# A change to a kernel

A Trainium2 kernel in raw Bass. Each change is traced through the code before it is run; then its result is given, and at the end why.

## The inputs

From the reference program:

~~~python
kernel_name = 'mk_xattn_ffn_d2_seqx_r8_b511b6'
~~~

The reference program's inputs, by name, type and shape:

~~~text
x: float32 [4, 256, 128]
ctx_1024: float32 [4, 512, 128]
mask_BxSxS2_bf1: bool [4, 256, 512]
mask_Bx1xSxS2_ik1: int32 [4, 1, 256, 512]
L0_xattn_Wq: float32 [128, 128]
L0_xattn_Wkv: float32 [128, 256]
L0_xattn_Wo: float32 [128, 128]
L0_ffn_W_r: float32 [128, 128]
L0_ffn_W_k: float32 [128, 128]
L0_ffn_W_v: float32 [128, 128]
L0_ffn_mu_r: float32 [128]
L0_ffn_mu_k: float32 [128]
L1_xattn_wQ_w: float32 [128, 128]
L1_xattn_wQ_b: float32 [128]
L1_xattn_wK_w: float32 [128, 128]
L1_xattn_wK_b: float32 [128]
L1_xattn_wV_w: float32 [128, 128]
L1_xattn_wV_b: float32 [128]
L1_xattn_wO_w: float32 [128, 128]
L1_xattn_wO_b: float32 [128]
L1_ffn_router_w: float32 [8, 128]
L1_ffn_gate_w: float32 [8, 352, 128]
L1_ffn_up_w: float32 [8, 352, 128]
L1_ffn_down_w: float32 [8, 128, 352]
~~~

## The kernel

This version passes the check below. Parts that the changes do not touch are left out, as marked.

~~~python
import concourse.bass as bass
from concourse import mybir
from contextlib import ExitStack
F32 = mybir.dt.float32
BF16 = mybir.dt.bfloat16
I32 = mybir.dt.int32
U32 = mybir.dt.uint32
ALU = mybir.AluOpType
ACT = mybir.ActivationFunctionType
AX_X = mybir.AxisListType.X
P = 128
B, SQ, SK, D = 4, 256, 512, 128
QT, KT = SQ // P, SK // P
TILES = B * QT
TOK = B * SQ
# ... lines 16 to 19 left out
GH = 4
GROUPS = H1 // GH
UNITS = B * GROUPS
MROWS = 2 * GH
R = MROWS + ROWS
E, I = 8, 352
ITILES = [(0, 128), (128, 128), (256, 96)]
HALF = P // 2
PHASE_BATCHES = (range(B // 2), range(B // 2, B))
PHASE_TOK = tuple(SQ * len(bs) for bs in PHASE_BATCHES)
# ... lines 30 to 37 left out
BIG = float(2 ** 32)
# ... lines 39 to 58 left out
N0 = B * H0 * QT
# ... lines 60 to 67 left out
def beside0(offsets, extra):
    out = {u: list(extra.get(u, ())) for u in range(SLOTS)}
    for name, at in offsets.items():
        for b in range(AHEAD if at < 0 else 0, B):
# ... lines 72 to 152 left out
def build(nc, x_d, ctxT_d, m0_d, m1_d, m1k_d, w_d, moe_d, c_d, sel_d, out_d):
    scrK = nc.dram_tensor("k_parts_dram", (B, SPLIT, P, SK), BF16, kind="Internal").ap()
    scrQ = nc.dram_tensor("q_parts_dram", (B, SPLIT, P, SQ), BF16, kind="Internal").ap()
    bins_d = [nc.dram_tensor(f"binned{ph}_dram", (n, ROW), F32, kind="Internal").ap() for ph, n in enumerate(BINS_ROWS)]
    with ExitStack() as ctx:
        def sb(name, shape, dt=F32):
            return ctx.enter_context(nc.sbuf_tensor(name, shape, dt))[:]
        def sem(name):
            return ctx.enter_context(nc.semaphore(name))
        ps = ctx.enter_context(nc.psum_tensor("banks", [P, 8, 512], F32))[:]
        PLACES = {f"S{k}": ps[:, k, :] for k in range(4)} | {f"T{k}": ps[:, 4 + k, :] for k in range(2)}
        PLACES |= {"A": ps[:, 6, :], "M": ps[:, 7, :]}
        k_raw = sb("k_region", [P, 16384])
        q_raw = sb("q_region", [P, 8192])
        p_raw = sb("p_region", [P, 8192])
# ... lines 168 to 174 stand in the diff
        lnT = sb("normed_T", [P, TOK])
        w = sb("weights", [P, WTOT])
        cst = sb("constants", [P, CTOT])
        identB = sb("ident_bf", [P, P], BF16)
        onesB = sb("ones_bf", [P, P], BF16)
        triB = sb("tri_bf", [P, P], BF16)
        binsB = sb("bins_bf", [P, QT * E], BF16)
        mixed = sb("mixed_weights", [P, 4, P])
        ln2T = sb("normed2_T", [P, SQ + 1])
        kact = sb("key_act", [P, SQ])
        gate = sb("gate", [P, QT, D])
        fq = sb("some_key", [P, 2, SQ], BF16)
        ln3T = sb("normed3_T", [P, SQ])
        q_rest = sb("q_split_rest", [P, SQ])
        q_parts = sb("q_split_parts", [P, SPLIT, SQ], BF16)
        stats = sb("ln_stats", [P, TILES, 6])
        mv = sb("ln_mean_var", [P, TILES, 2])
        rstd = sb("ln_rstd", [P, TILES])
        veps = sb("ln_var_eps", [P, TILES])
        mhalf = sb("minus_half", [P, TILES])
        omu = sb("one_minus_mu", [P, 2])
        mn0 = sb("min0", [P, N0])
        den0 = sb("sum0", [P, N0])
        rd0 = sb("inv_sum0", [P, N0])
        mx1 = sb("max1", [P, 2, QT, GH])
        nm1 = sb("neg_max1_parts", [P, 2, QT, 2, GH], BF16)
        rden = sb("inv_sum1", [P, 2, QT, GH])
# ... lines 202 to 210 left out
        kst = k_raw.bitcast(BF16)
        qst = q_raw.bitcast(BF16)
        q0T = q_raw[:, 0:1024]
        m0u = q_raw[:, 1024:2048].bitcast(m0_d.dtype)
        v0 = q_raw[:, 2048:4096].rearrange("p (t c) -> p t c", t=B * KT)
# ... lines 216 to 218 left out
        m1i = k_raw[:, 8192:12288].bitcast(I32).rearrange("p (t k) -> p t k", t=TILES)
        m1ki = k_raw[:, 12288:16384].bitcast(I32).rearrange("p (b t k) -> p b t k", b=B, t=KT)
        pr0 = p_raw[:, 0:4096].rearrange("p (r k) -> p r k", r=8)
        pt0 = p_raw[:, 4096:8192].rearrange("p (r h t q) -> p r h t q", r=2, h=H0, t=KT)
        pt = p_raw.rearrange("p (r j t q) -> p r j t q", r=2, j=GH, t=KT)
        otok = c_raw[:, 0:1024].rearrange("p (t c) -> p t c", t=TILES)
        osb = c_raw[:, 1024:1536].rearrange("p (r q) -> p r q", r=2)
        blank = c_raw[:, 1536:1536 + ROW]
        n3T = m0b.bitcast(F32)[:, 0:1024]
        rt = m0b.bitcast(F32)[:, 1024:2048]
        moe_w = k_raw[:, 0:E * EXPERT]
        stage = k_raw[:, E * EXPERT:(E + STAGES) * EXPERT].rearrange("p (r n) -> p r n", r=STAGES)
        gin = q_raw[:, 0:STEPS * ROW].rearrange("p (s c) -> p s c", s=STEPS)
        ginT = q_raw[:, 4112:4368].rearrange("p (r q) -> p r q", r=2)
        hT = q_raw[:, 4368:5136].rearrange("p (r q) -> p r q", r=2)
        eg = q_raw[:, 5136:5840].rearrange("p (r q) -> p r q", r=2)
        hh = q_raw[:, 5840:6544].rearrange("p (r q) -> p r q", r=2)
        yo = q_raw[:, 6544:6544 + YBUFS * D].rearrange("p (r q) -> p r q", r=YBUFS)
        te = lambda c, b: rt[:, c + 16 * b:c + 16 * (b + 1)].rearrange("p (t e) -> p t e", e=E)
        hotB = rt[:, 320:352].bitcast(BF16)
        slot_u = rt[:, 640:648].bitcast(U32)
        experts = [rt[0:1, c:c + 2 * n].bitcast(I32) for c, n in zip((848, 868), PHASE_STEPS)]
# ... lines 241 to 248 stand in the diff
        const_bf, tri_set, ones_set, mix_done, row0_set = sem("const_bf"), sem("tri_set"), sem("ones_set"), sem("mix_done"), sem("row0_set")
        ln0_done, ln2_done, ln3_done, ln4_done = sem("ln0_done"), sem("ln2_done"), sem("ln3_done"), sem("ln4_done")
# ... lines 251 to 263 stand in the diff
        nm_hi, rd_done = sem("neg_max1_high"), sem("inv_sum1_done")
        sq_ready, sq_used = sem("score_q_ready"), sem("score_q_used")
        negmax1, max_rows = sem("negmax1"), sem("max_rows")
        st_ready, exp1 = sem("score_k_ready"), sem("exp1")
        moe_w_in, blank_set, ids_set = sem("moe_w_in"), sem("blank_set"), sem("ids_set")
        bins_blank = [sem(f"bins_blank{ph}") for ph in range(2)]
        staged = [sem(f"staged{r}") for r in range(STAGES)]
        onehot_done, slot_done, experts_done = sem("onehot_done"), sem("slot_done"), sem("experts_done")
        rows_done = sem("rows_done")
        scattered = sem("scattered")
        gin_in = [sem(f"gin_in{s}") for s in range(STEPS)]
        gT_ready, gT_copied = sem("gT_ready"), sem("gT_copied")
        gu_ready, eg_done, silu_done, h_done = sem("gu_ready"), sem("eg_done"), sem("silu_done"), sem("h_done")
        hT_ready, hT_copied, y_ready, y_copied = sem("hT_ready"), sem("hT_copied"), sem("y_ready"), sem("y_copied")
        out_done = [sem(f"out_done{r}") for r in range(YBUFS)]
# ... lines 279 to 281 left out
        def half(job):
            return bank(job)[:, 0:SQ]
# ... lines 284 to 291 left out
            ins.then_inc(full[JOBS[job][0]], 1)
        def emptied(ins, job):
            ins.then_inc(free[JOBS[job][0]], 1)
        def copied(eng, job):
            k, before = JOBS[job]
            eng.wait_ge(free[k], before + 1)
        def pipeline(step, first=-2, end=STEPS + 1):
            for s in range(first, end):
                step(s, s % 2, lambda n: 0 <= n < STEPS)
        @block.sync
# ... lines 302 to 309 stand in the diff
            context(0)
            for b in range(1, B):
                sp.dma_start(row[:, QT * b:QT * (b + 1), D:2 * D], rows_of(b)).then_inc(x_in[b], 16)
# ... lines 313 to 320 stand in the diff
                sp.wait_ge(k_split, b + 1)
# ... lines 322 to 329 stand in the diff
            def queries_out(b):
                sp.dma_start(q_raw[0:MROWS, b * 2048:(b + 1) * 2048].rearrange("p (u n) -> p u n", u=2),
                             sel_d[MROWS:2 * MROWS, :].unsqueeze(1).broadcast_to([MROWS, 2, 1024])).then_inc(q_in[b], 16)
                sp.wait_ge(q_split, b + 1)
                sp.dma_start(scrQ[b].rearrange("j p n -> p j n"), q_parts).then_inc(q_wr, 16)
                sp.wait_ge(q_wr, 16 * (b + 1))
                for i in range(SPLIT):
# ... lines 337 to 361 stand in the diff
            sp.wait_ge(m1k_conv, B)
            keys_back(3)
            queries_out(2)
            queries_out(3)
            sp.wait_ge(st_ready, 2 * GROUPS * GH)
            sp.dma_start(moe_w[:, 0:7 * EXPERT], moe_d[:, 0:7 * EXPERT]).then_inc(moe_w_in, 16)
            sp.wait_ge(st_ready, 3 * GROUPS * GH)
            sp.dma_start(moe_w[:, 7 * EXPERT:], moe_d[:, 7 * EXPERT:]).then_inc(moe_w_in, 16)
            second = {}
            def whose(ph, steps):
                lo = PHASE_STEPS[ph] + steps[0] - PHASE_AT[ph]
                _, r = nc.values_load_multi_w_load_instructions(experts[ph][:, lo:lo + len(steps)], engines=[sp.engine], min_val=0,
                                                                max_val=E - 1,
                                                                skip_runtime_bounds_check_because="the table is clamped to it")
                for k, s in enumerate(steps):
                    second[s] = r[k]
            def weights_in(s):
                if s >= STAGES:
                    sp.wait_ge(y_ready, s - STAGES + 1)
                sp.dma_start(stage[:, s % STAGES, :], moe_d[:, bass.ds(second[s] * EXPERT, EXPERT)]).then_inc(staged[s % STAGES], 16)
            sp.wait_ge(experts_done, 1)
# ... lines 383 to 386 left out
            sp.wait_ge(st_ready, UNITS * GH)
            for s in range(STAGES_SOONER, PHASE_STEPS[0]):
                weights_in(s)
            sp.wait_ge(experts_done, 2)
            whose(1, range(PHASE_AT[1], STEPS))
            for s in range(PHASE_AT[1], STEPS):
                if s == PHASE_AT[1] + 2:
                    sp.wait_ge(gin_in[s - 1], 16)
                weights_in(s)
            for r in range(YBUFS):
                sp.wait_ge(out_done[r], 16 * len(range(r, STEPS, YBUFS)))
        @block.gpsimd
        def _(pool):
            g = nc.gpsimd
            def inverse_root(what, b):
                pool.wait_ge(var_ready, NORM[what, b])
                ts = slice(QT * b, QT * (b + 1))
                g.tensor_tensor(rstd[:, ts], veps[:, ts], mhalf[:, ts], ALU.pow).then_inc(rstd_ready, 1)
                kind = {"s2": "n2", "s3": "n3", "s4": "n4"}.get(what)
                if (kind, b) in SCALED_BY_POOL:
                    pool.wait_ge(rstd_ready, NORM[what, b])
                    for t in range(QT * b, QT * (b + 1)):
                        last = g.tensor_scalar(ln(t), x(t), mv[:, t, 0:1], rstd[:, t:t + 1], ALU.subtract, ALU.mult)
# ... lines 410 to 416 stand in the diff
                copied(pool, f"K{b}")
                if b >= 2:
                    pool.wait_ge(k_wr, 16 * (b - 1))
                g.tensor_copy(p[:, 0, :], f).then_inc(k_part, 1)
                pool.wait_ge(k_part, 3 * b + 1)
                g.tensor_tensor(f, f, p[:, 0, :], ALU.subtract).then_inc(k_part, 1)
                pool.wait_ge(k_part, 3 * b + 2)
                g.tensor_copy(p[:, 1, :], f).then_inc(k_part, 1)
                pool.wait_ge(k_part, 3 * b + 3)
                g.tensor_tensor(p[:, 2, :], f, p[:, 1, :], ALU.subtract).then_inc(k_split, 1)
            def output_bias(b):
# ... lines 428 to 430 left out
                g.tensor_tensor(xs, xs, W("bO").unsqueeze(1).broadcast_to([P, QT, D]), ALU.add).then_inc(xb_done, 1)
# ... lines 432 to 438 left out
            g.tensor_copy(identB, ident).then_inc(const_bf, 1)
# ... lines 440 to 463 left out
            copied(pool, f"V{B - 1}")
            g.memset(blank[:, 0:2 * D], 0.0).then_inc(blank_set, 1)
            g.memset(blank[:, 2 * D:ROW].bitcast(I32), NO_TOKEN).then_inc(blank_set, 1)
            def scatter(b):
# ... lines 468 to 470 left out
                for t in range(QT * b, QT * (b + 1)):
                    g.indirect_dma_start(bins_d[phase_of(b)], bass.IndirectOffsetOnAxis(ap=slot_u[:, t:t + 1], axis=0),
                                         row[:, t, :], None).then_inc(scattered, 16)
            def rows_in(s):
# ... lines 475 to 477 left out
                g.indirect_dma_start(gin[:, s, :], None, bins_d[ph], bass.IndirectOffsetOnAxis(ap=row_at[:, s:s + 1], axis=0))\
                    .then_inc(gin_in[s], 16)
            def max_rows_to_heads(u):
                copied(pool, f"X{u}")
                first = u * GH * SQ
                src = qst[0:MROWS, first:first + SQ].unsqueeze(1).broadcast_to([MROWS, GH - 1, SQ])
                dst = qst[0:MROWS, first + SQ:first + GH * SQ].rearrange("p (j q) -> p j q", j=GH - 1)
# ... lines 485 to 504 left out
            def step(s, par, there):
# ... lines 506 to 509 left out
                        inverse_root(kind, b)
                    if kind == "pos":
                        scatter(b)
                if there(s - 1):
                    pool.wait_ge(gin_in[s - 1], 16)
                    pool.wait_ge(y_copied, s)
                    g.indirect_dma_start(out_d, bass.IndirectOffsetOnAxis(ap=gin[:, s - 1, 2 * D:ROW].bitcast(U32), axis=0),
                                         yo[:, (s - 1) % YBUFS, :], None, bounds_check=TOK - 1, oob_is_err=False)\
                        .then_inc(out_done[(s - 1) % YBUFS], 16)
            pipeline(step)
        @block.scalar
# ... lines 521 to 527 stand in the diff
                job = f"{kind}{b}"
                if kind == "lnT":
                    arrived(act, job)
                    emptied(a.activation(lnT[:, tokens(b)], half(job), ACT.Copy), job)
                if kind == "q":
                    arrived(act, job)
                    emptied(a.activation(q0T[:, tokens(b)], half(job), ACT.Copy, scale=-float(D0) ** -0.5), job)
                if kind == "k0_":
                    arrived(act, job)
                    emptied(a.activation(k0T[:, b * SK:(b + 1) * SK], bank(job), ACT.Copy), job)
                if kind == "v0_":
                    arrived(act, job)
                    emptied(a.activation(v0[:, b * KT:(b + 1) * KT, :], bank(job).rearrange("p (t c) -> p t c", t=KT), ACT.Copy), job)
# ... lines 541 to 545 left out
                if kind == "l2T":
                    arrived(act, job)
                    act.wait_ge(row0_set, 1)
                    emptied(a.activation(ln2T[:, 1:SQ + 1], half(job), ACT.Copy), job)
                if kind == "PV":
                    arrived(act, job)
                    emptied(a.activation(lnT[:, tokens(b)], half(job), ACT.Copy), job)
                if kind == "kk":
                    arrived(act, job)
                    if b >= 1:
                        arrived(act, f"vv{b - 1}")
                    emptied(a.activation(kact, half(job), ACT.Relu), job)
                if kind == "rr":
                    arrived(act, job)
                    emptied(a.activation(gate, half(job).rearrange("p (t c) -> p t c", t=QT), ACT.Tanh, scale=0.5), job)
                if kind == "l3T":
                    arrived(act, job)
                    emptied(a.activation(ln3T, half(job), ACT.Copy), job)
                if kind == "oT":
                    arrived(act, job)
                    emptied(a.activation(lnT[:, tokens(b)], half(job), ACT.Copy), job)
# ... lines 567 to 573 stand in the diff
                a.activation(pr0[:, u % 8, :], pr0[:, u % 8, :], ACT.Exp, bias=mn0[:, u:u + 1], scale=-1.0,
                             accum_out=den0[:, u:u + 1]).then_inc(exp0, 1)
            def weights0_by_key(u):
                b, q, h = u // 4, u // 2 % 2, u % 2
                arrived(act, f"T{u}")
                if b >= 2:
                    arrived(act, f"PV{b - 2}")
                emptied(a.activation(pt0[:, b % 2, h, :, q * P:(q + 1) * P], bank(f"T{u}").rearrange("p (t q) -> p t q", t=KT),
                                     ACT.Copy), f"T{u}")
            for kind in ("lnT", "k0_", "q"):
                beside(kind, 0)
# ... lines 585 to 594 left out
            def minus_max_rows(u):
                arrived(act, f"X{u}")
                src = half(f"X{u}")[:, 0:P].bitcast(BF16)[0:MROWS, :]
                emptied(a.activation(qst[0:MROWS, u * GH * SQ:u * GH * SQ + SQ], src, ACT.Copy), f"X{u}")
            def copy_out(u):
                arrived(act, f"W{u}")
                if u >= 2:
                    arrived(act, f"O{u - 2}")
                emptied(a.activation(osb[:, u % 2, :], half(f"W{u}"), ACT.Copy), f"W{u}")
            def exps(u, j):
                n = 4 * u + j
                act.wait_ge(st_ready, n + 1)
                if j == 0 and u >= 2:
                    arrived(act, f"W{u - 2}")
                c = 2 * (j % 2)
                a.activation(pt[:, u % 2, j, :, :].rearrange("p (c t) q -> p c (t q)", c=2), ps[:, c:c + 2, :],
                             ACT.Exp, scale=float(D1) ** -0.5).then_inc(exp1, 1)
# ... lines 612 to 621 stand in the diff
                    act.wait_ge(h_done, n - 1)
                a.activation(eg[:, n % 2, :], ps[:, 4 - 2 * (n % 2), 0:I], ACT.Tanh, scale=0.5).then_inc(eg_done, 1)
            def turned_rows(n):
                act.wait_ge(gT_ready, n + 1)
                if n >= 2:
                    act.wait_ge(gu_ready, n - 1)
                a.activation(ginT[:, n % 2, :], ps[:, 0 if n else 4, 0:P], ACT.Copy).then_inc(gT_copied, 1)
            def turned_h(n):
                act.wait_ge(hT_ready, n + 1)
                if n >= 2:
                    act.wait_ge(y_ready, n - 1)
                for k, (c, rows) in enumerate(ITILES):
                    last = a.activation(hT[0:rows, n % 2, k * P:(k + 1) * P], ps[0:rows, 1, k * P:(k + 1) * P], ACT.Copy, scale=0.5)
# ... lines 635 to 647 left out
            for u in range(UNITS):
                for j in range(GH):
                    if (u, j) in BINS_FILLED_AT:
                        ph = BINS_FILLED_AT[u, j]
                        act.wait_ge(blank_set, 2)
                        act.dma_start(bins_d[ph].rearrange("(s p) c -> p s c", p=P),
                                      blank.unsqueeze(1).broadcast_to([P, BINS_ROWS[ph] // P, ROW])).then_inc(bins_blank[ph], 16)
# ... lines 655 to 672 left out
        def _(dve):
# ... lines 674 to 687 left out
            def layer_scale(what, b, done):
                dve.wait_ge(rstd_ready, NORM[NORM_OF[what], b])
                for t in range(QT * b, QT * (b + 1)):
                    last = v.tensor_scalar(ln(t), x(t), mv[:, t, 0:1], rstd[:, t:t + 1], ALU.subtract, ALU.mult)
                last.then_inc(done, 1)
            def beside(kind, b):
# ... lines 694 to 700 left out
                if kind == "mix":
                    dve.wait_ge(w_in, 16)
                    chain(v.tensor_scalar(omu[:, :], w[:, WCOL["mu_r"][0]:WCOL["mu_r"][0] + 2], -1.0, 1.0, ALU.mult, ALU.add))
                    for n, (name, mu) in enumerate((("Wk", W("mu_k")), ("Wk", omu[:, 1:2]), ("Wr", W("mu_r")), ("Wr", omu[:, 0:1]))):
                        v.tensor_scalar(mixed[:, n, :], W(name), mu, None, ALU.mult).then_inc(mix_done, 1)
                if kind == "V":
                    arrived(dve, job)
                    emptied(v.tensor_tensor(v1[:, b * KT:(b + 1) * KT, :, 0:D1],
                                            bank(job).rearrange("p (t h d) -> p t h d", t=KT, h=H1),
                                            W("bV").rearrange("p (h d) -> p h d", h=H1).unsqueeze(1).broadcast_to([P, KT, H1, D1]),
                                            ALU.add), job)
                if kind == "wo":
# ... lines 713 to 715 left out
                    for h in range(H0):
                        for q in range(QT):
                            t, u = QT * b + q, 4 * b + 2 * q + h
                            at = (QT * q + h) * D
                            ins = v.scalar_tensor_tensor(x(t), bank(job)[:, at:at + D], rd0[:, u:u + 1], x(t), ALU.mult, ALU.add)
# ... lines 721 to 726 left out
                if kind == "k2":
                    copied(dve, f"kk{b}")
                    v.tensor_tensor(kact, kact, kact, ALU.mult).then_inc(kact_done, 1)
                if kind == "vv":
                    copied(dve, f"rr{b}")
                    arrived(dve, job)
                    ins = v.scalar_tensor_tensor(gate, gate, 1.0, half(job).rearrange("p (t c) -> p t c", t=QT), ALU.add, ALU.mult)
                    emptied(ins, job)
                if kind == "s3":
                    copied(dve, f"vv{b}")
                    xs = row[:, QT * b:QT * (b + 1), D:2 * D]
                    chain(v.scalar_tensor_tensor(xs, gate, 0.5, xs, ALU.mult, ALU.add))
                if kind in ("s2", "s3", "s4"):
                    layer_stats(ts).then_inc(var_ready, 1)
                if kind == "n3" and (kind, b) not in SCALED_BY_POOL:
                    layer_scale("n3", b, ln3_done)
                if kind == "c1":
                    dve.wait_ge(m1_in, 16)
                    v.tensor_scalar(m1b[:, ts[0]:ts[-1] + 1, :], m1i[:, ts[0]:ts[-1] + 1, :], 0.0, -BIG, ALU.is_equal, ALU.mult)\
# ... lines 746 to 752 stand in the diff
                    copied(dve, job)
                if kind == "Q":
                    arrived(dve, job)
                    ins = v.scalar_tensor_tensor(q_rest, half(job), W("bQ"), fq[:, b % 2, :], ALU.add, ALU.mult)
                    emptied(ins, job)
                    copied(dve, job)
                if kind == "parts":
                    if b >= 1:
                        dve.wait_ge(q_wr, 16 * b)
                    chain(v.tensor_copy(q_parts[:, 0, :], q_rest))
                    chain(v.tensor_tensor(q_rest, q_rest, q_parts[:, 0, :], ALU.subtract))
                    chain(v.tensor_copy(q_parts[:, 1, :], q_rest))
                    v.tensor_tensor(q_parts[:, 2, :], q_rest, q_parts[:, 1, :], ALU.subtract).then_inc(q_split, 1)
                if kind == "wO":
# ... lines 767 to 769 left out
                    ins = v.tensor_tensor(xs, xs, half(job).rearrange("p (t c) -> p t c", t=QT), ALU.add)
# ... lines 771 to 774 left out
                if kind == "lg" and b < B - 1:
# ... lines 776 to 791 left out
            def one_hot(b):
                direct = b == B - 1
# ... lines 794 to 799 left out
                for t in range(QT):
                    ins = v.scalar_tensor_tensor(rank[:, t, :], lgv[:, t, :], mxl[:, t:t + 1], C("rank8")[:, 0:E], ALU.is_equal, ALU.mult)
# ... lines 802 to 810 left out
                for t in range(QT):
                    at = E * (QT * b + t)
                    ins = v.tensor_scalar(hotB[:, at:at + E], floored[:, t, :], mxw[:, t:t + 1], None, ALU.is_equal)
                ins.then_inc(onehot_done, 1)
                dve.wait_ge(onehot_done, b + 1)
            cnt_at = slice(QT * E, QT * E + E)
            flags, ntile, spare, tend = rt[:, 880:944], rt[:, 400:408], rt[:, 408:416], rt[:, 416:424]
            def places(b):
                ph, slotf, job = phase_of(b), per_tile(424, b), f"pos{b}"
                arrived(dve, job)
                for t in range(QT):
                    at = E * (QT * b + t)
                    ins = v.tensor_tensor_reduce(out=te(192, b)[:, t, :], in0=bank(job)[:, E * t:E * (t + 1)], in1=hotB[:, at:at + E], scale=1.0,
                                                 scalar=0.0, op0=ALU.mult, op1=ALU.add, accum_out=slotf[:, t:t + 1])
                if b == PHASE_BATCHES[ph][-1]:
                    n = BIN_HALVES[ph]
                    ins = v.tensor_tensor(flags.rearrange("p (e j) -> p e j", e=E), bank(job)[:, cnt_at].unsqueeze(2).broadcast_to([P, E, n]),
# ... lines 828 to 831 left out
            def table_ends(ph):
# ... lines 833 to 835 left out
                alongside(v.tensor_scalar(spare, ntile, -1.0, float(n), ALU.mult, ALU.add))
                chain(v.tensor_tensor(upto, ntile.unsqueeze(1).broadcast_to([P, E, E]), C("upto").rearrange("p (e j) -> p e j", e=E), ALU.mult))
                chain(v.reduce_sum(tend, upto, AX_X))
            def table(ph):
# ... lines 840 to 844 left out
                chain(v.tensor_tensor(st8, tend.unsqueeze(1).broadcast_to([P, n, E]), C("slot_tile")[:, 0:n * E].rearrange("p (s e) -> p s e", e=E), ALU.is_le))
                alongside(v.reduce_sum(ex, st8, AX_X))
                chain(v.tensor_tensor(skip, st8, spare.unsqueeze(1).broadcast_to([P, n, E]), ALU.mult))
# ... lines 848 to 850 left out
                for r in range(2):
                    half_of = slice(HALF * r, HALF * (r + 1))
                    v.scalar_tensor_tensor(row_at[half_of, PHASE_AT[ph]:PHASE_AT[ph] + k], skipped[half_of].rearrange("p (s r) -> p s r", r=2)[:, :, r],
                                           float(HALF), C("row0")[half_of, 0:k], ALU.mult, ALU.add).then_inc(rows_done, 1)
            def masked_min(u):
# ... lines 856 to 862 left out
                ins = v.tensor_tensor_reduce(out=pr0[:, u % 8, :], in0=bank(f"S{u}"), in1=m0b[:, t * SK:(t + 1) * SK], scale=1.0,
# ... lines 864 to 880 left out
            def minus_maximum(u):
# ... lines 882 to 884 left out
                v.tensor_scalar(nm1[:, par, :, 0, :], mx1[:, par, :, :], -1.0, None, ALU.mult).then_inc(nm_hi, 1)
                dve.wait_ge(nm_hi, u + 1)
                v.scalar_tensor_tensor(nm1[:, par, :, 1, :], mx1[:, par, :, :], -1.0, nm1[:, par, :, 0, :],
                                       ALU.mult, ALU.subtract).then_inc(negmax1, 1)
            beside("s0", 0)
            dve.wait_ge(m0_in[0], 16)
            for t in range(QT):
                c = slice(t * SK, (t + 1) * SK)
                chain(v.tensor_scalar(m0b[:, c], m0u[:, c], 1.0, -3.4e38, ALU.subtract, ALU.mult))
# ... lines 894 to 906 left out
            def maxima(h):
# ... lines 908 to 910 left out
                for q in range(QT):
                    dve.wait_ge(sq_ready, 2 * (h - LEAD) + q + 1)
                    maximum(u, j, q, ps[:, 4 + q, :]).then_inc(sq_used, 1)
            def normalise(u):
                par, b, grp = u % 2, u // 4, u % 4
                arrived(dve, f"O{u}")
                src = half(f"O{u}").rearrange("p (q j c) -> p q j c", q=QT, j=GH)
# ... lines 918 to 920 left out
                emptied(v.tensor_tensor(dst, src[:, :, :, 0:D1], rden[:, par, :, :].unsqueeze(3).broadcast_to([P, QT, GH, D1]),
                                        ALU.mult), f"O{u}")
# ... lines 923 to 937 left out
            def step(s, par, there):
# ... lines 939 to 943 left out
                if there(s + 1):
                    dve.wait_ge(eg_done, s + 2)
                    v.scalar_tensor_tensor(eg[:, nxt, :], eg[:, nxt, :], 1.0, ps[:, 4 - 2 * nxt, 0:I], ALU.add, ALU.mult)\
# ... lines 947 to 950 left out
                    v.tensor_tensor(hh[:, nxt, :], ps[:, 5 - 2 * nxt, 0:I], eg[:, nxt, :], ALU.mult).then_inc(h_done, 1)
                for kind, b in BESIDE2.get((s, 2), []):
                    beside(kind, b)
                if there(s - 1):
# ... lines 955 to 957 left out
                    v.tensor_tensor(yo[:, (s - 1) % YBUFS, :], ps[:, 6, 0:P], gin[:, s - 1, D:2 * D], ALU.add).then_inc(y_copied, 1)
# ... lines 959 to 962 left out
        def _(pe):
            m = nc.tensor
            def transposes(job, src, n):
                for t in range(n):
                    last = m.transpose(bank(job)[:, t * P:(t + 1) * P], src(t), ident)
                filled(last, job)
            def by_token(job, src, weight):
                for t in range(QT):
                    last = m.matmul(bank(job)[:, t * P:(t + 1) * P], src(t), W(weight), start=True, stop=True)
                filled(last, job)
# ... lines 973 to 979 stand in the diff
                for t in range(KT):
                    last = m.matmul(bank(job)[:, t * P:(t + 1) * P], cx[:, t * P:(t + 1) * P], W(weight), start=True, stop=True)
                filled(last, job)
            def beside(kind, b):
                if kind not in PLACE:
                    return
                job = f"{kind}{b}"
                claim(pe, job)
                if kind == "lnT":
                    pe.wait_ge(ln0_done, b + 1)
                    transposes(job, lambda t: ln(QT * b + t), QT)
                if kind == "q":
                    copied(pe, f"lnT{b}")
                    filled(m.matmul(half(job), W("Wq0"), lnT[:, b * SQ:(b + 1) * SQ], start=True, stop=True), job)
                if kind == "k0_":
                    filled(m.matmul(bank(job), W("Wk0"), context(b), start=True, stop=True), job)
                if kind == "v0_":
                    values(job, b, "Wv0")
                if kind == "K":
                    pe.wait_ge(w_in, 16)
                    filled(m.matmul(bank(job), W("wK"), context(b), start=True, stop=True), job)
# ... lines 1001 to 1003 left out
                if kind == "PV":
# ... lines 1005 to 1007 left out
                    for t in range(KT):
                        for h in range(H0):
                            last = m.matmul(half(job)[D0 * h:D0 * (h + 1), :], v0[:, b * KT + t, D0 * h:D0 * (h + 1)],
                                            pt0[:, b % 2, h, t, :], start=t == 0, stop=t == KT - 1)
# ... lines 1012 to 1020 left out
                if kind == "kk":
# ... lines 1022 to 1024 left out
                    m.matmul(half(job), mixed[:, 0, :], ln2T[:, 1:SQ + 1], start=True, stop=False)
                    filled(m.matmul(half(job), mixed[:, 1, :], ln2T[:, 0:SQ], start=False, stop=True), job)
# ... lines 1027 to 1038 left out
                if kind == "fm":
                    pe.wait_ge(m1k_conv, b + 1)
                    pe.wait_ge(ones_set, 1)
                    for t in range(KT):
                        last = m.matmul(half(job), onesB, m1kb[:, b, t, :], start=t == 0, stop=t == KT - 1)
                    filled(last, job)
                if kind == "Q":
                    copied(pe, f"l3T{b}")
                    filled(m.matmul(half(job), W("wQ"), ln3T, start=True, stop=True), job)
# ... lines 1048 to 1061 left out
                if kind == "pos":
# ... lines 1063 to 1066 left out
                    m.matmul(out, triB, hotB[:, QT * E * b:QT * E * (b + 1)], start=True, stop=False, skip_group_check=True)
                    m.matmul(out, onesB, binsB, start=False, stop=False, skip_group_check=True)
                    before = range(QT * PHASE_BATCHES[ph][0], QT * b + 1)
                    for t in before:
                        n = min(QT, QT * (b + 1) - 1 - t)
                        last = m.matmul(out[:, (QT - n) * E:].rearrange("p (t e) -> p t e", e=E), onesB,
                                        hotB[:, t * E:(t + 1) * E].unsqueeze(1).broadcast_to([P, n, E]), start=False, stop=t == before[-1],
                                        skip_group_check=True)
                    if b == PHASE_BATCHES[ph][-1]:
                        tiles = range(QT * PHASE_BATCHES[ph][0], QT * (b + 1))
                        for t in tiles:
                            last = m.matmul(bank(job)[:, QT * E:QT * E + E], onesB, hotB[:, t * E:(t + 1) * E], start=t == tiles[0],
                                            stop=t == tiles[-1], skip_group_check=True)
                    filled(last, job)
            def scores0(u):
                b, q, h = u // 4, u // 2 % 2, u % 2
                job = f"S{u}"
                claim(pe, job)
                copied(pe, f"q{b}")
                copied(pe, f"k0_{b}")
                r = slice(D0 * h, D0 * (h + 1))
                filled(m.matmul(bank(job), q0T[r, at(b, q)], k0T[r, b * SK:(b + 1) * SK], start=True, stop=True), job)
            def score_q(u, j, q, out):
# ... lines 1090 to 1096 stand in the diff
            beside("lnT", 0)
            pe.wait_ge(w0_in, 16)
            beside("k0_", 0)
            beside("q", 0)
            for u in range(4):
                scores0(u)
            for kind in ("lnT", "k0_", "q"):
                beside(kind, 1)
            for u in range(SLOTS):
                for n in scores_at(u):
                    scores0(n)
                for kind, b in EARLY0[u]:
                    beside(kind, b)
                if u < N0:
                    claim(pe, f"T{u}")
                    pe.wait_ge(exp0, u + 1)
                    transposes(f"T{u}", lambda t: pr0[:, u % 8, t * P:(t + 1) * P], KT)
# ... lines 1114 to 1120 left out
            def scores_q(h):
# ... lines 1122 to 1124 left out
                for q in range(QT):
# ... lines 1126 to 1128 left out
                    else:
                        copied(pe, ("K", "V")[q] + str(B - 1))
                    score_q(u, j, q, ps[:, 4 + q, :]).then_inc(sq_ready, 1)
            def scores_k(u, j):
# ... lines 1133 to 1135 left out
                if j == 1:
                    pe.wait_ge(max_rows, u + 1)
                if u % 4 == 0 and j == 0:
                    pe.wait_ge(m1k_conv, b + 1)
                if n >= 2:
                    pe.wait_ge(exp1, n - 1)
                else:
                    for c in range(2):
                        copied(pe, f"QS{2 * LEAD - 4 + 2 * n + c}")
                first = 2 * (j % 2)
                if biased(u, j):
# ... lines 1147 to 1157 stand in the diff
                    for t in range(2):
                        k = (u * GH + j) * SK + (2 * c + t) * P
                        last = m.matmul(ps[:, first + c, t * SQ:(t + 1) * SQ], kst[0:R, k:k + P],
                                        qst[0:R, (u * GH + j) * SQ:(u * GH + j + 1) * SQ], start=False, stop=True, skip_group_check=True)
                last.then_inc(st_ready, 1)
            def weigh(u):
                b = u // 4
                claim(pe, f"W{u}")
                pe.wait_ge(exp1, 4 * (u + 1))
                if u % 4 == 0:
                    copied(pe, f"V{b}")
                for t in range(KT):
                    for j in range(GH):
                        last = m.matmul(half(f"W{u}")[32 * j:32 * j + VW, :], v1[:, b * KT + t, u % 4 * GH + j, :], pt[:, u % 2, j, t, :],
                                        start=t == 0, stop=t == KT - 1)
                filled(last, f"W{u}")
            def turn_max(u):
                claim(pe, f"X{u}")
                pe.wait_ge(negmax1, u + 1)
                out = half(f"X{u}")[:, 0:P].bitcast(BF16)
                for q in range(QT):
                    last = m.transpose(out[0:MROWS, q * P:(q + 1) * P], nm1[:, u % 2, q, :, :].rearrange("p a j -> p (a j)"), identB)
# ... lines 1180 to 1197 left out
            def gate_up(n, amid=None):
# ... lines 1199 to 1203 left out
                for k in range(2):
                    first, second = (half_weights(n, r, k * I, I) for r in range(2))
                    to = 4 + k - 2 * (n % 2)
                    m.matmul(ps[0:HALF, to, 0:I], ginT[:, n % 2, 0:HALF], first, start=True, stop=True)
                    last = m.matmul(ps[HALF:P, to, 0:I], ginT[:, n % 2, HALF:P], second, start=True, stop=True)
# ... lines 1209 to 1211 left out
            def turn_rows(n):
# ... lines 1213 to 1215 left out
                m.transpose(ps[:, 0 if n else 4, 0:P], gin[:, n, 0:D], ident).then_inc(gT_ready, 1)
            def turn_h(n):
# ... lines 1218 to 1220 left out
                for k, (c, rows) in enumerate(ITILES):
                    last = m.transpose(ps[0:rows, 1, k * P:(k + 1) * P], hh[:, n % 2, c:c + rows], ident)
                last.then_inc(hT_ready, 1)
            def down(n):
# ... lines 1225 to 1227 left out
                for k, (_, rows) in enumerate(ITILES):
                    first, second = (half_weights(n, r, 2 * I + k * D, D) for r in range(2))
                    c = k * P + HALF
                    m.matmul(ps[0:HALF, 6, 0:P], hT[0:rows, n % 2, c - HALF:c], first[0:rows], start=k == 0, stop=k == 2)
                    last = m.matmul(ps[HALF:P, 6, 0:P], hT[0:rows, n % 2, c:c + HALF], second[0:rows], start=k == 0, stop=k == 2)
# ... lines 1233 to 1275 left out
def kernel(**inputs):
    import numpy as np
    import concourse.bacc as bacc
    from concourse.bass_utils import run_bass_kernel_spmd
    a = {k: np.asarray(v) for k, v in inputs.items()}
    def by_dim(t):
        return t.reshape(t.shape[0], H1, D1).transpose(0, 2, 1).reshape(t.shape[0], D)
    def col(t):
        return t.reshape(D, 1)
    kv = a["L0_xattn_Wkv"]
    by_head = np.zeros((D, H0, D), np.float32)
    for h in range(H0):
        by_head[D0 * h:D0 * (h + 1), h] = a["L0_xattn_Wo"][D0 * h:D0 * (h + 1)]
    packed = {
        "Wq0": a["L0_xattn_Wq"], "Wk0": kv[:, :D], "Wv0": kv[:, D:], "Wo0": by_head.reshape(D, H0 * D),
# ... lines 1291 to 1294 left out
        "bQ": by_dim(a["L1_xattn_wQ_b"].reshape(1, D)).T, "bK": by_dim(a["L1_xattn_wK_b"].reshape(1, D)).T,
        "bV": np.broadcast_to(a["L1_xattn_wV_b"], (P, D)), "bO": np.broadcast_to(a["L1_xattn_wO_b"], (P, D)),
    }
    weights = np.concatenate([packed[n] for n, _ in W_SIZES], axis=1)
    q = np.arange(P)
    const = np.zeros((P, CTOT), np.float32)
    def put(name, value):
        const[:, CCOL[name][0]:CCOL[name][1]] = np.asarray(value, np.float32).reshape(-1, CCOL[name][1] - CCOL[name][0])
    e = np.arange(E)
    put("ident", np.eye(P))
    put("tri", q[:, None] < q[None, :])
    put("rank8", np.tile(E - e, QT))
    put("floor8", np.tile(0.5 * (e == E - 1), QT))
    put("thresholds", np.tile(HALF * np.arange(BIN_HALVES[0]), E))
    put("upto", e[None, :] <= e[:, None])
    put("bins", np.tile(PHASE_TOK[0] // P * e, QT))
    put("row0", P * np.arange(PHASE_STEPS[0])[None, :] + q[:, None])
    put("slot_tile", np.repeat(np.arange(2 * PHASE_STEPS[0]), E))
    ids = (np.arange(TILES)[None, :] * P + q[:, None]).astype(np.int32)
    const[:, CCOL["ids"][0]:CCOL["ids"][1]] = ids.view(np.float32)
    select = np.zeros((2 * MROWS, GH, SK // 2), np.uint32)
    for r in range(MROWS):
        select[r, r % GH] = 0x3F803F80
    def rows(t):
        return np.ascontiguousarray(t.reshape(TILES, P, SK).transpose(1, 0, 2)).reshape(P, TILES * SK)
    experts = np.zeros((D, E, EXPERT), np.float32)
    experts[:, :, 0:I] = a["L1_ffn_gate_w"].transpose(2, 0, 1)
    experts[:, :, I:2 * I] = a["L1_ffn_up_w"].transpose(2, 0, 1)
# ... lines 1323 to 1330 stand in the diff
        "mask0_dram": rows(a["mask_BxSxS2_bf1"].view(np.uint8)),
        "mask1_dram": rows(m1).reshape(P, TILES, SK),
        "mask1k_dram": by_key.reshape(B * KT, P, SQ).transpose(1, 0, 2),
        "weights_dram": weights,
        "experts_dram": experts.reshape(D, E * EXPERT),
        "const_dram": const,
        "select_dram": select.reshape(2 * MROWS, GH * SK // 2).view(np.float32),
    }
    arrays = {k: np.ascontiguousarray(t) for k, t in arrays.items()}
    nc = bacc.Bacc("TRN2", target_bir_lowering=False, num_devices=1)
# ... lines 1341 to 1344 left out
    return r.results[0]["out_dram"].reshape(B, SQ, D)
~~~

## The check

Each version is built for the chip and then run in the instruction-level simulator with its race detector on. The run must end, and the outputs must be finite and agree with the reference within bounds. A version can fail by a data race, a semaphore race, a deadlock, NaN or inf, wrong values, a read of memory that it has not written, or a refusal by the build. The simulator fills memory that was never written with NaN and refuses most reads of bytes that still belong to an earlier tile.

## Change 1, to the kernel above

~~~diff
--- before.py
+++ after.py
@@ -168,7 +168,7 @@
         c_raw = sb("ctx_region", [P, 2048])
         m0b = sb("mask0_bias", [P, TILES * SK], BF16)
         m1b = sb("mask1_bias", [P, TILES, SK], BF16)
-        m1kb = sb("mask1_bias_by_key", [P, B, 6, SQ], BF16)
+        m1kb = sb("mask1_bias_by_key", [P, B, KT, SQ], BF16)
         v1 = sb("values1", [P, B * KT, H1, VW])
         junk = sb("scores_unused", [P, 2, SK], BF16)
         row = sb("token_rows", [P, TILES, ROW])
@@ -241,8 +241,8 @@
         row_at = rt[:, 976:976 + STEPS].bitcast(U32)
         x_in = [sem(f"x_in{b}") for b in range(B)]
         ident_in, w0_in, w_in, c_in = sem("ident_in"), sem("w0_in"), sem("w_in"), sem("c_in")
-        ctx_in = [sem(f"ctx_in{b}") for b in range(B)]
-        m0_in = [sem(f"m0_in{b}") for b in range(B)]
+        ctx_in = [sem(f"ctx_in{b}") for b in range(B - 1)]
+        m0_in = [sem(f"m0_in{b}") for b in range(2)]
         m1_in, m1k_in = sem("m1_in"), sem("m1k_in")
         full = {k: sem(f"place_full_{k}") for k in PLACES}
         free = {k: sem(f"place_free_{k}") for k in PLACES}
@@ -251,13 +251,13 @@
         dve_step = sem("dve_step")
         half_set, var_ready, rstd_ready = sem("half_set"), sem("var_ready"), sem("rstd_ready")
         m0_conv, m1_conv, m1k_conv = sem("m0_conv"), sem("m1_conv"), sem("m1k_conv")
-        m1k_straight = [sem(f"m1k_straight{b}") for b in range(B)]
         bias_set = sem("bias_set")
         exp0 = sem("exp0")
         k_part, k_split, k_wr = sem("k_part"), sem("k_split"), sem("k_wr")
         q_split, q_wr = sem("q_split"), sem("q_wr")
         k_in = [sem(f"k_in{b}") for b in range(B)]
         q_in = [sem(f"q_in{b}") for b in range(B)]
+        k_ones_in = sem("k_ones_in")
         kact_done = sem("kact_done")
         xb_done = sem("xb_done")
         vones = sem("values_ones")
@@ -302,8 +302,8 @@
         def _(sp):
             def rows_of(b):
                 return x_d.rearrange("(t p) c -> p t c", p=P)[:, QT * b:QT * (b + 1), :]
-            def context(b):
-                sp.dma_start(c_raw[:, b * SK:(b + 1) * SK], ctxT_d[:, b * SK:(b + 1) * SK]).then_inc(ctx_in[b], 16)
+            def context(b, n=1):
+                sp.dma_start(c_raw[:, b * SK:(b + n) * SK], ctxT_d[:, b * SK:(b + n) * SK]).then_inc(ctx_in[b], 16)
             sp.dma_start(row[:, 0:QT, D:2 * D], rows_of(0)).then_inc(x_in[0], 16)
             sp.dma_start(ident, c_d[:, 0:C_FIRST]).then_inc(ident_in, 16)
             sp.dma_start(w[:, 0:W_FIRST], w_d[:, 0:W_FIRST]).then_inc(w0_in, 16)
@@ -313,8 +313,7 @@
             context(1)
             sp.dma_start(w[:, W_FIRST:], w_d[:, W_FIRST:]).then_inc(w_in, 16)
             sp.dma_start(cst[:, C_FIRST:], c_d[:, C_FIRST:]).then_inc(c_in, 16)
-            context(2)
-            context(3)
+            context(2, 2)
             sp.dma_start(m1ki, m1k_d).then_inc(m1k_in, 16)
             sp.dma_start(m1i, m1_d).then_inc(m1_in, 16)
             def keys_out(b):
@@ -322,8 +321,9 @@
                 sp.dma_start(scrK[b].rearrange("i p n -> p i n"), k_parts[:, b % 2, :, :]).then_inc(k_wr, 16)
             def keys_back(b):
                 sp.wait_ge(k_wr, 16 * (b + 1))
-                sp.dma_start(k_raw[0:MROWS, b * 4096:(b + 1) * 4096].rearrange("p (u n) -> p u n", u=GROUPS),
-                             sel_d[0:MROWS, :].unsqueeze(1).broadcast_to([MROWS, GROUPS, GH * SK // 2])).then_inc(k_in[b], 16)
+                if b % 2 == 0:
+                    sp.dma_start(k_raw[0:MROWS, b * 4096:(b + 2) * 4096].rearrange("p (u n) -> p u n", u=2 * GROUPS),
+                                 sel_d[0:MROWS, :].unsqueeze(1).broadcast_to([MROWS, 2 * GROUPS, GH * SK // 2])).then_inc(k_ones_in, 16)
                 sp.dma_start(kst[MROWS:R, b * H1 * SK:(b + 1) * H1 * SK],
                              scrK[b].rearrange("i (d h) n -> (i d) (h n)", h=H1).unsqueeze(1)
                              .broadcast_to([SPLIT * D1, SPLIT, H1 * SK])).then_inc(k_in[b], 16)
@@ -337,25 +337,16 @@
                     at = MROWS + i * SPLIT * D1
                     sp.dma_start(qst[at:at + SPLIT * D1, b * H1 * SQ:(b + 1) * H1 * SQ],
                                  scrQ[b].rearrange("j (d h) n -> d j (h n)", h=H1)).then_inc(q_in[b], 16)
-            def masks_straight(b):
-                sp.wait_ge(m1k_conv, b + 1)
-                for half in range(2):
-                    r, o = 64 * half, 64 * (half ^ 1)
-                    sp.dma_start(m1kb[o:o + 64, b, KT:, :], m1kb[r:r + 64, b, 0:2, :]).then_inc(m1k_straight[b], 16)
             keys_out(0)
             keys_back(0)
             keys_out(1)
             keys_back(1)
             keys_out(2)
-            masks_straight(0)
-            masks_straight(1)
             arrived(sp, f"S{N0 - 1}")
             sp.wait_ge(m0_conv, TILES - QT)
             queries_out(0)
             keys_out(3)
             sp.wait_ge(m1_conv, B)
-            masks_straight(2)
-            masks_straight(3)
             keys_back(2)
             arrived(sp, f"PV{B - 1}")
             queries_out(1)
@@ -410,7 +401,7 @@
                     last.then_inc({"n2": ln2_done, "n3": ln3_done, "n4": ln4_done}[kind], 1)
             def mask0(t):
                 c = slice(t * SK, (t + 1) * SK)
-                pool.wait_ge(m0_in[t // QT], 16)
+                pool.wait_ge(m0_in[1], 16)
                 g.tensor_scalar(m0b[:, c], m0u[:, c], 1.0, -3.4e38, ALU.subtract, ALU.mult).then_inc(m0_conv, 1)
             def split_keys(b):
                 f, p = k_rest, k_parts[:, b % 2]
@@ -521,7 +512,8 @@
         def _(act):
             a = nc.scalar
             def masks_in(b):
-                act.dma_start(m0u[:, b * QT * SK:(b + 1) * QT * SK], m0_d[:, b * QT * SK:(b + 1) * QT * SK]).then_inc(m0_in[b], 16)
+                n = 1 if b == 0 else B - 1
+                act.dma_start(m0u[:, b * QT * SK:(b + n) * QT * SK], m0_d[:, b * QT * SK:(b + n) * QT * SK]).then_inc(m0_in[b], 16)
             def tokens(b):
                 return slice(b * SQ, (b + 1) * SQ)
             def beside(kind, b):
@@ -567,7 +559,7 @@
                 if kind == "nT":
                     arrived(act, job)
                     emptied(a.activation(n3T[:, tokens(b)], half(job), ACT.Copy), job)
-            for b in range(B):
+            for b in range(2):
                 masks_in(b)
             def weights0(u):
                 copied(act, f"S{u}")
@@ -612,10 +604,10 @@
             def set_bias(u, j):
                 b = u // 4
                 if u % 4 == 0:
-                    act.wait_ge(m1k_straight[b], 32)
+                    act.wait_ge(m1k_conv, b + 1)
                 act.wait_ge(exp1, 4 * u + j - 1)
                 c = 2 * (j % 2)
-                a.activation(ps[:, c:c + 2, :], m1kb[:, b, 2:6, :].rearrange("p (c t) q -> p c (t q)", c=2), ACT.Copy).then_inc(bias_set, 1)
+                a.activation(ps[:, c:c + 2, :], m1kb[:, b, :, :].rearrange("p (c t) q -> p c (t q)", c=2), ACT.Copy).then_inc(bias_set, 1)
             def gates(n):
                 act.wait_ge(gu_ready, n + 1)
                 if n >= 2:
@@ -746,7 +738,7 @@
                         .then_inc(m1_conv, 1)
                 if kind == "c1k":
                     dve.wait_ge(m1k_in, 16)
-                    v.tensor_scalar(m1kb[:, b, 0:KT, :], m1ki[:, b, :, :], 0.0, -BIG, ALU.is_equal, ALU.mult).then_inc(m1k_conv, 1)
+                    v.tensor_scalar(m1kb[:, b, :, :], m1ki[:, b, :, :], 0.0, -BIG, ALU.is_equal, ALU.mult).then_inc(m1k_conv, 1)
                 if kind == "fm":
                     arrived(dve, job)
                     emptied(v.tensor_scalar(fq[:, b % 2, :], half(job), -float(SK) * BIG, None, ALU.is_gt), job)
@@ -973,7 +965,7 @@
             def at(b, t):
                 return slice(b * SQ + t * P, b * SQ + (t + 1) * P)
             def context(b):
-                pe.wait_ge(ctx_in[b], 16)
+                pe.wait_ge(ctx_in[min(b, B - 2)], 16)
                 return c_raw[:, b * SK:(b + 1) * SK]
             def values(job, b, weight):
                 cx = context(b)
@@ -1090,7 +1082,8 @@
                 return m.matmul(out, qst[0:R, (u * GH + j) * SQ + q * P:(u * GH + j) * SQ + (q + 1) * P],
                                 kst[0:R, (u * GH + j) * SK:(u * GH + j + 1) * SK], start=True, stop=True)
             def batch_in(b):
-                pe.wait_ge(k_in[b], 32)
+                pe.wait_ge(k_ones_in, 16 * (b // 2 + 1))
+                pe.wait_ge(k_in[b], 16)
                 pe.wait_ge(q_in[b], 64)
             pe.wait_ge(ident_in, 16)
             pe.wait_ge(const_bf, 1)
@@ -1147,11 +1140,8 @@
                     pe.wait_ge(bias_set, 2 * u + j - 1)
                 else:
                     for c in range(2):
-                        for half in range(2):
-                            r = slice(64 * half, 64 * (half + 1))
-                            o = slice(64 * (half ^ c), 64 * ((half ^ c) + 1))
-                            m.matmul(ps[o, first + c, :], identB[r, r], m1kb[r, b, 2 - 2 * c:4 - 2 * c, :].rearrange("p t q -> p (t q)"),
-                                     start=True, stop=False, skip_group_check=True)
+                        m.matmul(ps[:, first + c, :], identB, m1kb[:, b, 2 * c:2 * c + 2, :].rearrange("p t q -> p (t q)"), start=True, stop=False,
+                                 skip_group_check=True)
                 if j == 1 and u >= 1:
                     weigh(u - 1)
                 for c in range(2):
@@ -1323,8 +1313,7 @@
     for n, (at, size) in enumerate(ITILES):
         experts[0:size, :, 2 * I + n * D:2 * I + (n + 1) * D] = a["L1_ffn_down_w"][:, :, at:at + size].transpose(2, 0, 1)
     m1 = a["mask_Bx1xSxS2_ik1"].reshape(B, SQ, SK)
-    by_key = m1.transpose(0, 2, 1).reshape(B, KT, 2, P // 2, SQ)
-    by_key = np.concatenate([by_key[:, KT // 2:, ::-1], by_key[:, :KT // 2]], axis=1)
+    by_key = m1.transpose(0, 2, 1)
     arrays = {
         "x_dram": a["x"].reshape(TOK, D),
         "ctxT_dram": a["ctx_1024"].reshape(B * SK, D).T,
~~~

### Trace

1. Hunks in order.
- `m1kb` shrinks from 6 to KT=4 slots per batch.
- `ctx_in` goes to 3 semaphores, `m0_in` to 2; `m1k_straight` goes; `k_ones_in` is new.
- SP `context(b, n)` lets `context(2, 2)` load batches 2 and 3.
- `keys_back` writes the selector rows for two batches when b is even, incrementing `k_ones_in`.
- `masks_straight` and its four calls go, with their `m1k_conv` waits.
- Pool `mask0` waits on `m0_in[1]`; ACT `masks_in` issues two DMAs.
- ACT `set_bias` waits on `m1k_conv` and reads all four slots; DVE `c1k` writes all four.
- PE `context` waits on `ctx_in[min(b, B - 2)]`; `batch_in` has new counts.
- The bias matmul becomes one 128-row matmul per bank; the host no longer permutes `by_key`.

2. Mask layout. Host: `by_key = m1.transpose(0, 2, 1)`, [4,512,256], reshaped to (16,128,256) and transposed to [128,16,256], so slot t of batch b holds keys 128t..128t+127. `c1k` copies that order. The score matmul for c, t uses keys `(2 * c + t) * P`, matching slots 2c and 2c+1. `set_bias` splits the four slots as (c t), the same order. The `fm` sum over slots does not depend on key order. The layout agrees at every reader.

3. Bias matmul. `identB` is [128,128] bf16; the moving operand is 2*256=512 columns and the output is one bank of 512 fp32. That is within the 512-column limit that the Trainium skill's TensorE page gives. `start=True` covers all four quadrants and sets all columns, so the later `start=False` writes add. No halves are left unwritten.

4. Do the bias readers see finished masks? `scores_k` keeps `pe.wait_ge(m1k_conv, b + 1)` at u%4==0, j==0, and ACT now waits for the same count. `c1k` alone writes `m1kb`, once per batch. Slots 4 and 5 have no remaining reader in print.

5. Context. `context(2, 2)` covers c_raw columns 1024:2048 and adds 16 to `ctx_in[2]`. PE maps b=2 and b=3 to index 2 and waits for 16. b=0 and b=1 keep their own semaphores. Both halves arrive in one DMA, so the full 16 covers them.

6. Mask 0. `masks_in(0)` loads columns 0:1024; `masks_in(1)`, n=3, loads 1024:4096. Together they cover 8 tiles of 512. DVE converts tiles 0 and 1 after `m0_in[0]`. The Pool tiles counted by `m0_conv, TILES - QT` are the other six, all in the second DMA. The printed waits match this split.

7. Semaphore counts in `batch_in`. b=0 and 1 wait for `k_ones_in` 16, b=2 and 3 for 32; `k_in[b]` gets one DMA of 16. Can the second selector DMA help meet the first wait of 16? SP never waits on `k_ones_in` between the two. The skill's DMA page warns of two DMAs in flight sharing a semaphore. Between the issues SP waits for `k_wr` 32 and later 48, `q_wr` 16, `S{N0 - 1}` and `m1_conv`; none of them is the first selector DMA's completion. The passing code has the same shape on `k_wr`: `keys_out(3)` can be issued before the wait for 48 in `keys_back(2)`, both on SP. That suggests the checker accepts one queue's sharing, but does not prove it. A lesser suspicion stays.

8. Selector bytes, b=0: k_raw[0:8, 0:8192], `u=2 * GROUPS`=8 groups of 4*512/2=1024 fp32 words. The size is right. `m1i` and `m1ki` begin at 8192, so this write misses them. Other tenants below 8192 may lie in the omitted view definitions.

9. Selector bytes, b=2: k_raw[0:8, 8192:16384]. `m1i` is 8192:12288 and `m1ki` is 12288:16384. The former b=2 write ended at 12288. The new one covers all of `m1ki` on partitions 0..7, which `c1k` reads for every batch.

10. What orders that write after `c1k` of batch 3? SP order is now `keys_out(3)`, `sp.wait_ge(m1_conv, B)`, `keys_back(2)`, `arrived(sp, PV3)`, `queries_out(1)`, and only then `sp.wait_ge(m1k_conv, B)`. `m1_conv` covers the `m1i` readers. Formerly `masks_straight(2)` and `(3)` stood before `keys_back(2)` and waited for `m1k_conv` 3 and 4; those waits left with the block. The remaining wait for 4 comes after the write.

11. Could an earlier wait imply it? `k_split` 4 comes from Pool's key split, which itself reads the K results, not `m1ki`; what Pool had waited for before that split sits in omitted lines. `q_split` 1 is batch 0's chain; through `fm` it implies `m1k_conv` 1, and more only by DVE's own order. `m1_conv` 4 would imply it only if DVE issues every `c1k` before its last `c1`. That order sits in the omitted schedule tables. The `m1ki` load precedes the `m1i` load on SP, a hint for `c1k` first; the separate late `m1k_conv` wait hints the other way. No printed line orders the pair.

12. Later batch: `keys_back(3)` writes partitions from MROWS up in columns 12288:16384 after `m1k_conv` 4, so that write is protected. Only the moved selector rows are exposed.

13. Weighing: layout, bias, context and mask 0 hold. The likeliest failure is the selector DMA overwriting `m1ki` while `c1k` of batch 2 or 3 may still read it: a data race in SBUF. The shared `k_ones_in` ranks behind it. The unseen DVE order could still rescue the version, so the forecast of a race is moderate.

Verdict before the run: it fails with a data race (chance of passing: 42 in 100).

### Result

The version failed with a semaphore race.

~~~text
SemaphoreRace: SP (I-89) increments semaphore 162:k_ones_in from 16 to 32 and is not ordered after PE (I-2673)'s wait for it >= 16, which can be met by SP (I-68) (incremented it to 16) and also by this update: on hardware the wait may pass after either.
~~~

## Trying a fix

Step 7 found it: I-68 and I-89 are SP's selector DMAs from `keys_back(0)` and `keys_back(2)`, I-2673 is PE's wait for 16 in `batch_in`. Each DMA needs its own semaphore. Step 10's `m1ki` overwrite, which no printed line orders, is guarded too, by waiting for `m1k_conv` before `keys_back(2)`.

~~~diff
--- before.py
+++ after.py
@@ -258,5 +258,5 @@
         k_in = [sem(f"k_in{b}") for b in range(B)]
         q_in = [sem(f"q_in{b}") for b in range(B)]
-        k_ones_in = sem("k_ones_in")
+        k_ones_in = [sem(f"k_ones_in{n}") for n in range(B // 2)]
         kact_done = sem("kact_done")
         xb_done = sem("xb_done")
@@ -324,5 +324,5 @@
                 if b % 2 == 0:
                     sp.dma_start(k_raw[0:MROWS, b * 4096:(b + 2) * 4096].rearrange("p (u n) -> p u n", u=2 * GROUPS),
-                                 sel_d[0:MROWS, :].unsqueeze(1).broadcast_to([MROWS, 2 * GROUPS, GH * SK // 2])).then_inc(k_ones_in, 16)
+                                 sel_d[0:MROWS, :].unsqueeze(1).broadcast_to([MROWS, 2 * GROUPS, GH * SK // 2])).then_inc(k_ones_in[b // 2], 16)
                 sp.dma_start(kst[MROWS:R, b * H1 * SK:(b + 1) * H1 * SK],
                              scrK[b].rearrange("i (d h) n -> (i d) (h n)", h=H1).unsqueeze(1)
@@ -348,4 +348,5 @@
             keys_out(3)
             sp.wait_ge(m1_conv, B)
+            sp.wait_ge(m1k_conv, B)
             keys_back(2)
             arrived(sp, f"PV{B - 1}")
@@ -1083,5 +1084,5 @@
                                 kst[0:R, (u * GH + j) * SK:(u * GH + j + 1) * SK], start=True, stop=True)
             def batch_in(b):
-                pe.wait_ge(k_ones_in, 16 * (b // 2 + 1))
+                pe.wait_ge(k_ones_in[b // 2], 16)
                 pe.wait_ge(k_in[b], 16)
                 pe.wait_ge(q_in[b], 64)
~~~

Each `k_ones_in` semaphore now gets one increment of 16, so no later update can meet PE's wait. The extra semaphore still leaves fewer than the passing kernel had. SP's wait for `m1k_conv` 4 stands where `masks_straight(3)` had the same wait, so a deadlock is unlikely. What remains is an unseen tenant of columns 4096:8192, which the first selector DMA now writes sooner, or an order that the removed waits supplied elsewhere. Chance of passing: 86 in 100.

The patched version passed the check.

The pass bears out the cause and cures the fault, though both mends ran together, so the one for `m1ki` is not proven; the patched version was not run on a chip. "Each DMA needs its own semaphore" is too strong: SP waiting for 16 before the second issue would also do. Batch 2's `keys_back` now waits for every `c1k`, as it did in the passing kernel through `masks_straight(3)`; the wait before `keys_back(3)` is now redundant.

## Why change 1 failed

For a wait for at least a count, an increment that the wait did not count is safe when it is ordered after the wait, or after the updates that the wait counted. Nothing printed gives either order here. Before the change, each batch's selector DMA raised `k_in[b]`, and PE waited for the full 32 of that batch's two DMAs, so no other batch's update could stand in.

On a chip, by the Trainium skill's DMA page, the engines that a DMA uses post their completions separately, and two DMAs in flight on one semaphore can satisfy a wait before the first has landed. The code has no wait on `k_ones_in` itself between the two issues. Harm would need the DMAs to overlap, which is not shown; not run.

The trace in hindsight. Step 7 found the exact pair and then left it as a lesser suspicion, because `k_wr` "has the same shape". That comparison does not settle the case. Pool waits on `k_wr` for 16 and 32, but SP itself waits for those counts in `keys_back(0)` and `keys_back(1)` before it issues the next increment. The wait for 48 is on SP, which issues the increments, and `keys_out(3)` stands before it in SP's own order; no message shows why the checker accepts it. The `k_ones_in` wait is on PE, and no printed line orders SP's second issue after it. Step 7's list of SP's waits leaves out `k_split`, `m0_conv` and `q_split`, which do not change the answer. Its finding that none is the first selector DMA's completion, together with the DMA page's warning it cited, already pointed to the race before the run.

Step 13 ranked the `m1ki` overwrite first and the verdict named a data race; the run reported a semaphore race. Steps 9 to 11 traced that hazard soundly as far as the printed lines go. The patched version does not have it, since a `sp.wait_ge(m1k_conv, B)` now stands before the DMA for b=2. Whether it was a live race is not shown: no run reported it, and none tested that wait alone.

To carry over. When several updates raise one semaphore and a wait counts only some of them, check that each update it does not count is ordered after that wait, or after the updates that it counts, for example by a wait that shows those complete; if neither order holds and the uncounted update could stand in for a counted one in meeting the wait, the count is ambiguous.
